# A change to a kernel

A Trainium2 kernel in raw Bass. Each change is traced through the code before it is run; then its result is given, and at the end why.

## The inputs

From the reference program:

~~~python
kernel_name = 'mk_xattn_ffn_d1_seqx_r4_f78b94'
~~~

The reference program's inputs, by name, type and shape:

~~~text
x: float32 [4, 512, 256]
ctx_1024: float32 [4, 1024, 256]
mask_BxS2_ik0: int32 [4, 1024]
L0_xattn_w_q: float32 [256, 256]
L0_xattn_w_k: float32 [256, 256]
L0_xattn_w_v: float32 [256, 256]
L0_xattn_w_o: float32 [256, 256]
L0_ffn_ln1_weight: float32 [256]
L0_ffn_ln1_bias: float32 [256]
L0_ffn_ln2_weight: float32 [256]
L0_ffn_ln2_bias: float32 [256]
L0_ffn_qkv_weight: float32 [384, 256]
L0_ffn_proj_weight: float32 [256, 256]
L0_ffn_router_weight: float32 [8, 256]
L0_ffn_moe_w1: float32 [8, 256, 512]
L0_ffn_moe_w2: float32 [8, 512, 256]
~~~

## The kernel

This version passes the check below. Parts that the changes do not touch are left out, as marked.

~~~python
import numpy as np
import collections
import concourse.bass as bass
from concourse import mybir
from contextlib import ExitStack
F32 = mybir.dt.float32
F32R = mybir.dt.float32r
BF16 = mybir.dt.bfloat16
I32 = mybir.dt.int32
U32 = mybir.dt.uint32
ALU = mybir.AluOpType
ACT = mybir.ActivationFunctionType
AX = mybir.AxisListType
P = 128
B, SQ, SK, D = 4, 512, 1024, 256
H, DK = 16, 16
KC = D // P
QT, KT = SQ // P, SK // P
NT = B * QT
EPS = 1e-5
MASKED = -10000.0
PAIRS = 4
UNITS = 2 * B
QUADS = 2 * UNITS
GROUPS = QUADS * KT
R_MASK = 3 * DK
R_MAX = R_MASK + 1
R_ALL = R_MAX + 2
HALF = 64
AHEAD = 4
LEAD = 3
def final(order, *begin):
    return next(j for j in reversed(order) if j[:len(begin)] == begin)
def attention_order():
    def maxes(quad):
        return [("max", quad, hp, qt, kh) for hp in range(2) for qt in range(QT) for kh in range(2)] + [("nm", quad), ("mxt", quad)]
    before = [("rate", 0), ("xn", 0), ("w", "q"), ("c", 0, 1), ("w", "k"), ("mask", 0), ("xT", 0), ("k", 0, 1, 0), ("k", 0, 1, 1), ("rope", 0, 1), ("c", 0, 0),
              ("q", 0, 0), ("q", 0, 1), ("rope", 0, 2), ("k", 0, 0, 0), ("k", 0, 0, 1), ("rope", 0, 0), ("w", "v"), ("w", "o")]
    before += [("v", 0, g, n) for g in range(2) for n in range(2)]
    before += [("rate", 1), ("c", 1, 0), ("k", 1, 0, 0), ("k", 1, 0, 1), ("rope", 1, 0), ("c", 1, 1)] + maxes(0)
    before += [*maxes(1)[:2], ("k", 1, 1, 0), *maxes(1)[2:AHEAD], ("k", 1, 1, 1), ("rope", 1, 1)]
    timed = []
    for b in range(B):
        g, t = 32 * b, b + 1
        if t < B:
            timed += [(max(g - 3.5, 0), ("xn", t)), (g + (0.5 if b else 2.5), ("xT", t))]
            timed += [(g + x, ("q", t, n // 2, n % 2)) for n, x in enumerate((3, 4, 6, 7) if b else (4, 5, 6, 7))] + [(g + 7.5, ("rope", t, 2))]
            timed += [(g + 13.2 + n, ("v", t, n // 4, n // 2 % 2, n % 2)) for n in range(8)]
        if t + 1 < B:
            timed += [(g + 16.5, ("c", t + 1, 0)), (g + 20.5, ("c", t + 1, 1))]
            timed += [(g + 21.2 + n, ("k", t + 1, n // 4, n // 2 % 2, n % 2)) for n in range(8)] + [(g + 24.5, ("rope", t + 1, 0)), (g + 28.5, ("rope", t + 1, 1))]
        if b > 0:
            timed += [(g + 2.2, ("oT", b - 1))] + [(g + x, ("oP", b - 1, n // 2, n % 2)) for n, x in enumerate((8, 10, 11, 12))]
    for quad in range(QUADS - 1):
        timed.append((8 * quad + 9.1, ("out", quad)))
    timed += [(GROUPS - 12.8, ("oT0", B - 1)), (GROUPS - 9.5, ("oP0", B - 1))]
    for quad in range(1, QUADS):
        first, last = max(8 * (quad - 1) - LEAD, 0), 8 * quad - LEAD
        todo = maxes(quad)[AHEAD if quad == 1 else 0:]
        timed += [(first + (last - first) * n / (len(todo) - 2), j) for n, j in enumerate(todo[:-2])] + [(last - 0.01, todo[-2]), (last + 0.1, todo[-1])]
    timed.sort(key=lambda x: x[0])
    late = 1 + max(int(t) for t, j in timed if j[0] in ("max", "nm", "mxt"))
    def steps_of(g):
        here = [j for t, j in timed if int(t) == g]
        tops, rest = [[j for j in here if (j[0] == "max") == is_max] for is_max in (True, False)]
        if g >= late:
            return [("job", ("pair", g)), ("score", 4 * g + 2), ("score", 4 * g + 3), ("weigh", g - 1)] + [("job", j) for j in rest]
        steps = [("score", 4 * g)] + [("job", j) for j in tops[:1]] + [("score", 4 * g + 1)] + [("weigh", g - 1)] * (g > 0)
        steps += [("score", 4 * g + 2)] + [("job", j) for j in tops[1:2]] + [("score", 4 * g + 3)]
        return steps + [("job", j) for j in tops[2:] + rest]
    steps = [steps_of(g) for g in range(GROUPS)]
    after = [("moments", 0), ("warm", GROUPS), ("out", QUADS - 1), ("warm", GROUPS + 1), ("oT1", B - 1), ("warm", GROUPS + 2), ("oP1", B - 1, 0), ("tile0", 0), ("oP1", B - 1, 1), ("warm", GROUPS + 3)]
    after += [("root0", 0), ("again0", 0), ("root0", 1), ("rates0", 0)]
    order = before + [j for now in steps for what, j in now if what == "job"] + after
    index = {j: n for n, j in enumerate(order)}
    assert len(index) == len(order)
    for b in range(1, B):
        assert index[("xT", b - 1)] < index[("xn", b)] and index[final(order, "q", b - 1)] < index[("xT", b)]
        assert all(index[final(order, "v", b - 1, g)] < index[("c", b, g)] for g in range(2))
        assert b < 2 or index[final(order, "oP", b - 2)] < index.get(("oT", b - 1), index.get(("oT0", b - 1)))
    return order, index, before, steps, after
SEAM = {GROUPS: 4, GROUPS + 1: 7, GROUPS + 2: 4, GROUPS + 3: 8}
FILL = 684
FILL_AT = range(5, 62)
def cross_attention(nc, ctx, io, xt, wide, narrow, values, ident, mv1, rates, split_dram, list_dram):
    order, index, before, group_steps, after = attention_order()
    def sb(name, shape, dt=F32):
        return ctx.enter_context(nc.sbuf_tensor(name, shape, dt))
    def sem(name):
        return ctx.enter_context(nc.semaphore(name))
    rate1, rate2, shift1, shift2 = rates
    w_hi = {w: sb(f"w{w}_hi", [P, KC, D], F32R) for w in "qkvo"}
    w_lo = {w: sb(f"w{w}_lo", [P, KC, D], F32R) for w in "qkvo"}
    tab = sb("tab", [P, 2, 2, 512])
    keep = [sb(f"keep{i}", [P, 512]) for i in range(2)]
    stats = sb("stats", [P, NT, 6])
    mv = sb("mv", [P, NT, 2])
    varc = sb("varc", [P, NT])
    std = sb("std", [P, NT])
    rstd = sb("rstd", [P, NT])
    xT_hi = sb("xT_hi", [P, KC, SQ], F32R)
    xT_lo = sb("xT_lo", [P, KC, SQ], F32R)
    craw = sb("craw", [P, KC, 512])
    c_hi = [sb(f"c_hi{i}", [P, KC, 512], F32R) for i in range(2)]
    c_lo = [sb(f"c_lo{i}", [P, KC, 512], F32R) for i in range(2)]
    turn_a = [sb(f"turn_a{i}", [P, 2, 512]) for i in range(2)]
    turn_b = [sb(f"turn_b{i}", [P, 2, 512]) for i in range(2)]
    qst = [sb(f"qst{i}", [P, PAIRS, SQ], F32R) for i in range(3)]
    kst = [sb(f"kst{i}", [P, PAIRS, SK], F32R) for i in range(3)]
    mx = [sb(f"mx{i}", [P, QT, 2, 2, 2]) for i in range(2)]
    nm = sb("nm", [P, QT, 2, 2])
    mh = [sb(f"mh{i}", [P, QT, 2, 2, 2], F32R) for i in range(2)]
    mxp, tiny = sb("mxp", [8, SQ]), sb("tiny", [P, 1])
    vaug = [sb(f"vaug{i}", [P, KT, H, DK + 1]) for i in range(2)]
    NP = 8
    probs = sb("probs", [P, NP, SQ])
    wraw = {w: probs[:, n, :].rearrange("p (k d) -> p k d", k=KC) for n, w in enumerate("qkvo")}
    turn_a.append(probs[:, 4:6, :])
    turn_b.append(probs[:, 6:8, :])
    outT = sb("outT", [P, SQ])
    ones = outT[0:2, :]
    rec = sb("rec", [P, 16])
    attn, xn = sb("attn", [P, QT, D]), sb("xn", [P, QT, D])
    aT_hi = sb("aT_hi", [P, KC, SQ], F32R)
    aT_lo = sb("aT_lo", [P, KC, SQ], F32R)
    mask_i, mask_s = attn[0:B * KT, 0, 0:P].bitcast(I32), attn[0:B * KT, 1, 0:P]
    q_dram = nc.dram_tensor("q_pieces", [B, 3, 2, P, SQ], F32, kind="Internal").ap()
    k_dram = nc.dram_tensor("k_pieces", [B, R_MAX, H, SK], F32, kind="Internal").ap()
    x_in = [sem(f"x_in{b}") for b in range(B)]
    w_in = {w: sem(f"w{w}_in") for w in "qkvo"}
    ident_in, mask_in = sem("ident_in"), sem("mask_in")
    tab_in = [sem(f"tab_in{i}") for i in range(2)]
    c_in, first_in, quad_in = sem("c_in"), sem("first_in"), sem("quad_in")
    ones_set, ones_in, mask_set = sem("ones_set"), sem("ones_in"), sem("mask_set")
    shut_out = [sem(f"shut_out{b}") for b in range(B)]
    keep_in = [sem(f"keep_in{i}") for i in range(2)]
    stack_in = [sem(f"stack_in{i}") for i in range(3)]
    split_in, split_out = [[sem(f"split_{n}{i}") for i in range(3)] for n in ("in", "out")]
    maxrow_in = [sem(f"maxrow_in{i}") for i in range(2)]
    turned_out = [sem(f"turned_out{i}") for i in range(3)]
    values_prepared, filled = sem("values_prepared"), sem("filled")
    var_set, std_set = sem("var_set"), sem("std_set")
    dve_step, pool_step = sem("dve_step"), sem("pool_step")
    pe_done, dve_done, act_done, pool_done = sem("pe_done"), sem("dve_done"), sem("act_done"), sem("pool_done")
    score_ready, exp_done, pv_done, outT_set = sem("score_ready"), sem("exp_done"), sem("pv_done"), sem("outT_set")
    BY_DVE = {("rope", 0, 2), ("rope", 0, 0)}
    def turned_by_dve(j):
        return ("rope", j[1], 2 if j[0] == "q" else j[2]) in BY_DVE
    def on_pe(j):
        return j[0] in ("xT", "q", "k", "v", "max", "mxt", "out", "oT", "oT0", "oT1", "oP", "oP0", "oP1", "warm")
    def on_act(j):
        return j[0] in ("w", "xT", "v", "mxt", "oT", "oT0", "oT1", "root0") or (j[0] in ("q", "k") and not turned_by_dve(j))
    def lo_by_pool(j):
        return j[0] == "c" and j[1] > 0 or j in (("w", "v"), ("w", "o"))
    def on_dve(j):
        return j[0] in ("xn", "xT", "max", "nm", "out", "oT", "oT0", "oT1", "oP", "oP1", "moments", "tile0", "again0", "rates0") or j in (("c", 0, 0), ("c", 0, 1)) or j in BY_DVE or (j[0] in ("q", "k") and turned_by_dve(j)) or (j[0] == "w" and not lo_by_pool(j))
    def on_pool(j):
        return lo_by_pool(j) or (j[0] == "rope" and j not in BY_DVE)
    def counted(mine):
        n, out = 0, {}
        for j in order:
            if mine(j):
                n += 1
                out[j] = n
        return out
    pe_no, act_no, dve_no, pool_no = counted(on_pe), counted(on_act), counted(on_dve), counted(on_pool)
    def in_ring(j):
        return j[0] in ("q", "k", "v", "mxt", "score", "oP") or j[0] == "out" and j[1] < QUADS - 1
    def emptied_by_act(j):
        return j[0] in ("v", "mxt") or j[0] in ("q", "k") and not turned_by_dve(j)
    ring = [j for j in before if in_ring(j)]
    for now in group_steps:
        ring += [("score", j) if what == "score" else j for what, j in now if what == "score" or what == "job" and in_ring(j)]
    ring_no = {j: n for n, j in enumerate(ring)}
    wide_slot, wide_before, held = {}, {}, None
    for j in order:
        if j[0] == "pair" or on_pe(j) and not in_ring(j) and j[0] != "warm":
            if j[0] == "oP1":
                wide_slot[j], wide_before[j] = held, None
                continue
            n = len(wide_slot) % 2 if held is None else 1 - held
            wide_slot[j] = n
            wide_before[j] = next((i for i in reversed(list(wide_slot)[:-1]) if wide_slot[i] == n), None)
            if j[0] == "oP0":
                held = n
    def by_pe(j):
        return pe_done, pe_no[j]
    def by_act(j):
        return act_done, act_no[j]
    def by_dve(j):
        return dve_done, dve_no[j]
    def by_pool(j):
        return pool_done, pool_no[j]
    def by_splitter(j):
        return by_pool(j) if lo_by_pool(j) else by_dve(j)
    def by_turner(j):
        return by_dve(j) if j in BY_DVE else by_pool(j)
    def last_of(*begin):
        return final(order, *begin)
    def pieces_of(j):
        return aT_hi if j[0] != "xT" else xT_hi, aT_lo if j[0] != "xT" else xT_lo
    def columns(h):
        return slice(D * h[0], D * h[0] + D) if h else slice(0, 512)
    def turned(j):
        return {"oT0": slice(0, 1), "oT1": slice(1, KC)}.get(j[0], slice(0, KC))
    def slot_of(j):
        return narrow[ring_no[j] % 3][:, :] if in_ring(j) else wide[wide_slot[j]]
    def emptied(j):
        if j[0] == "score":
            return exp_done, j[1] + 1
        if j[0] == "pair":
            return exp_done, 4 * j[1] + 2
        return by_act(j) if emptied_by_act(j) else by_dve(j)
    def slot_emptied(j):
        if in_ring(j):
            return emptied(ring[ring_no[j] - 3]) if ring_no[j] >= 3 else None
        return emptied(wide_before[j]) if wide_before[j] else None
    def score_bank(n):
        return wide[wide_slot["pair", n // 4]][:, n % 4, :] if ("pair", n // 4) in wide_slot and n % 4 < 2 else narrow[ring_no["score", n] % 3][:, :]
    def last_before(j, kinds):
        return next((i for i in reversed(order[:index[j]]) if i[0] in kinds), None)
    blocks = [j for j in order if j[0] == "rope"]
    in_sets = [j for j in blocks if j != ("rope", 0, 2)]
    def set_of(b, part):
        return 2 if (b, part) == (0, 2) else in_sets.index(("rope", b, part)) % 2
    def sets_stored(j):
        i = set_of(*j[1:])
        return turned_out[i], 48 * (1 if i == 2 else in_sets.index(j) // 2 + 1)
    def set_before(j):
        return in_sets[in_sets.index(j) - 2] if j in in_sets[2:] else None
    c_blocks = [(j[1], j[2]) for j in order if j[0] == "c" and j[1:] != (0, 0)]
    k_blocks = [j for j in blocks if j[2] < 2]
    def kept(j):
        n = k_blocks.index(j)
        return keep_in[n % 2], 16 * (n // 2 + 1)
    block = ctx.enter_context(nc.Block())
    @block.sync
    def _(sp):
        def load_x(b):
            sp.dma_start(xt[:, QT * b:QT * b + QT, :],
                         io["x"][SQ * b:SQ * b + SQ, :].rearrange("(t p) d -> p t d", p=P)).then_inc(x_in[b], 16)
        def load_context(b, g):
            n = c_blocks.index((b, g))
            if n > 0:
                sp.wait_ge(*by_splitter(("c", *c_blocks[n - 1])))
            sp.dma_start(craw[:, :, :], io["ctxT"][:, SK * b + 512 * g:SK * b + 512 * g + 512].rearrange("(k p) t -> p k t", p=P)).then_inc(c_in, 16)
        def load_keep(b, g):
            n = k_blocks.index(("rope", b, g))
            if n >= 2:
                sp.wait_ge(*by_turner(k_blocks[n - 2]))
            sp.dma_start(keep[n % 2][:, :].bitcast(I32), io["mask"].rearrange("(b k) p -> b (k p)", b=B)[b:b + 1, 512 * g:512 * g + 512].to_broadcast([P, 512])).then_inc(keep_in[n % 2], 16)
        def store_turned(b, part):
            sp.wait_ge(*by_turner(("rope", b, part)))
            i = set_of(b, part)
            for n, src in enumerate((turn_a, turn_a, turn_b) if part == 2 else (turn_a, turn_b, turn_a)):
                if part == 2:
                    dst = q_dram[b, n].rearrange("e p t -> p e t")
                else:
                    dst = k_dram[b, DK * n:DK * n + DK, :, 512 * part:512 * part + 512].rearrange("(e d) h t -> (d h) e t", e=2)
                sp.dma_start(dst, src[i][:, :, :]).then_inc(turned_out[i], 16)
        def stored(b, part):
            sp.wait_ge(*sets_stored(("rope", b, part)))
        def landed(u, heads):
            return quad_in if u == 0 and heads.start == 0 else stack_in[u % 3]
        def freed(u):
            if u >= 3:
                sp.wait_ge(score_ready, 64 * (u - 2))
        def load_queries(u, heads=slice(0, PAIRS)):
            b, c = divmod(u, 2)
            freed(u)
            stored(b, 2)
            q = q_dram[b].rearrange("a e (d c i h) t -> c i (a e d) h t", c=2, i=2, h=PAIRS)[c]
            for i in range(2):
                sp.dma_start(qst[u % 3][HALF * i:HALF * i + R_MASK, heads, :].bitcast(F32), q[i][:, heads, :]).then_inc(landed(u, heads), 16)
        def load_keys(u, heads=slice(0, PAIRS), parts=(0, 1)):
            b, c = divmod(u, 2)
            freed(u)
            for part in parts:
                stored(b, part)
            if c == 0:
                sp.wait_ge(shut_out[b], 16)
            tokens = slice(512 * parts[0], 512 * parts[-1] + 512)
            k = k_dram[b].rearrange("r (c i h) t -> c i r h t", c=2, i=2)[c]
            for i in range(2):
                sp.dma_start(kst[u % 3][HALF * i:HALF * i + R_MAX, heads, tokens].bitcast(F32), k[i][:, heads, tokens]).then_inc(landed(u, heads), 16)
        def load_table(half):
            sp.dma_start(tab[:, half, :, :], io["tab"][:, half]).then_inc(tab_in[half], 16)
        def load_max_rows(quad):
            u, h = quad // 2, 2 * (quad % 2)
            sp.wait_ge(*by_act(("mxt", quad)))
            for i in range(2):
                r = HALF * i
                sp.dma_start(qst[u % 3][r + R_MAX:r + R_ALL, h:h + 2, :].rearrange("a h t -> a (h t)").bitcast(F32),
                             mxp[4 * i:4 * i + 4, :]).then_inc(maxrow_in[quad % 2], 16)
# ... lines 295 to 349 left out
    def turn(engine, step, settle, b, part):
# ... lines 351 to 353 left out
        cos, sin = (tab[:, part % 2, n, :].unsqueeze(1).to_broadcast([P, 2, 512]) for n in range(2))
        if part < 2 and not taken:
            n = k_blocks.index(("rope", b, part))
            step(engine.tensor_scalar(keep[n % 2][:, :], keep[n % 2][:, :].bitcast(I32), 0.0, 0.0, ALU.is_equal, ALU.is_equal))
            settle()
            step(engine.tensor_tensor(a[:, :, :], a[:, :, :], keep[n % 2][:, :].unsqueeze(1).to_broadcast([P, 2, 512]), ALU.mult))
            settle()
        if part < 2 or not taken:
            step(engine.tensor_tensor(z[:, :, :], a[:, :, :], cos, ALU.mult))
            settle()
# ... lines 364 to 371 left out
    def lower(engine, lo, raw, hi):
        return engine.tensor_tensor(lo[:, :, :], raw[:, :, :], hi[:, :, :].bitcast(F32), ALU.subtract)
    @block.gpsimd
    def _(pool):
        steps = [0]
        def step(ins):
            steps[0] += 1
            ins.then_inc(pool_step, 1)
        def settle():
            pool.wait_ge(pool_step, steps[0])
        nc.gpsimd.memset(ones, 1.0).then_inc(ones_set, 1)
        pool.wait_ge(ones_set, 1)
# ... lines 384 to 391 left out
        for j in order:
            if not on_pool(j):
                continue
            if j[0] == "c":
# ... lines 396 to 417 left out
        def fetch(n):
            src, chunks, cols, _ = pieces[n]
            if n >= 3:
                pool.wait_ge(split_out[n % 3], 32 * (n // 3))
            dst = raws[n % 3][:, :, :].rearrange("p a b -> p (a b)")[:, 0:chunks * cols].rearrange("p (k n) -> p k n", k=chunks)
            pool.dma_start(dst, src.rearrange("(k p) n -> p k n", p=P)).then_inc(split_in[n % 3], 16)
# ... lines 424 to 440 left out
    def _(act):
        def load_weight(w):
            act.dma_start(wraw[w], io["w" + w].rearrange("(k p) n -> p k n", p=P)).then_inc(w_in[w], 16)
# ... lines 444 to 448 left out
        def fill(i):
            a, z = FILL * i, min(FILL * i + FILL, ROWS // P * WIDE)
            act.dma_start(list_dram.rearrange("(p a) c -> p (a c)", p=P)[:, a:z].bitcast(F32),
                          io["w1"].rearrange("e d f -> (e d f)").rearrange("(p n) -> p n", p=P)[:, 0:z - a]).then_inc(filled, 16)
        def job(j):
            kind = j[0]
            if kind == "rate":
                tiles = slice(0, QT) if j[1] == 0 else slice(QT, NT)
                act.wait_ge(var_set, j[1] + 1)
                nc.scalar.activation(std[:, tiles], varc[:, tiles], ACT.Sqrt).then_inc(std_set, 1)
            if not on_act(j):
                return
            if kind == "root0":
# ... lines 462 to 470 left out
            if kind in ("xT", "oT", "oT0", "oT1"):
                before_it = last_before(j, ("q",) if kind == "xT" else ("oP",))
                if before_it is not None:
                    act.wait_ge(*by_pe(before_it))
                dst, src = pieces_of(j)[0][:, turned(j), :], slot[:, turned(j), :]
# ... lines 476 to 496 left out
        def exponential(n):
            act.wait_ge(score_ready, n + 1)
            if n >= NP:
                act.wait_ge(pv_done, (n - NP) // 4 + 1)
            nc.scalar.activation(probs[:, n % NP, :], score_bank(n), ACT.Exp, scale=DK ** -0.5).then_inc(exp_done, 1)
        def exponential_of_pair(g):
            n = 4 * g
            act.wait_ge(score_ready, n + 2)
            act.wait_ge(pv_done, (n + 1 - NP) // 4 + 1)
            nc.scalar.activation(probs[:, n % NP:n % NP + 2, :], wide[wide_slot["pair", g]][:, :, :], ACT.Exp, scale=DK ** -0.5).then_inc(exp_done, 2)
        def take_out(quad):
            act.wait_ge(pv_done, 8 * (quad + 1))
            if quad >= 1:
                act.wait_ge(*by_pe(("out", quad - 1)))
            nc.scalar.activation(outT[:, :], values[:, :], ACT.Copy).then_inc(outT_set, 1)
        for j in before:
            job(j)
        act.wait_ge(ident_in, 16)
        nc.scalar.activation(tiny[:, :], ident[:, 0:1], ACT.Exp)
# ... lines 516 to 519 left out
        for g, now in enumerate(group_steps):
            if g in FILL_AT:
                fill(FILL_AT.index(g))
            for what, j in now:
                if what == "score":
                    exponential(j)
                elif what == "weigh" and j % 8 == 7:
                    take_out(j // 8)
                elif what == "job" and j[0] == "pair":
                    exponential_of_pair(g)
                elif what == "job":
                    job(j)
        take_out(QUADS - 1)
        nc.scalar.activation(tiny[:, :], ident[:, 0:1], ACT.Sqrt)
        for j in after:
            job(j)
        act.wait_ge(filled, 16 * len(FILL_AT))
    @block.vector
    def _(dve):
        steps = [0]
        def step(ins):
            steps[0] += 1
            ins.then_inc(dve_step, 1)
        def settle():
            dve.wait_ge(dve_step, steps[0])
        def statistics(i, batches):
            for b in batches:
# ... lines 547 to 558 left out
        def masks():
            dve.wait_ge(mask_in, 16)
            nc.vector.tensor_scalar(mask_s, mask_i, 0.0, MASKED * DK ** 0.5, ALU.is_equal, ALU.mult).then_inc(mask_set, 1)
        nc.vector.memset(values[:, :], 0.0).then_inc(values_prepared, 1)
        for j in order:
# ... lines 564 to 567 left out
            if kind == "mask":
                masks()
                continue
            if not on_dve(j):
                continue
            if on_pe(j):
# ... lines 574 to 626 left out
            elif kind == "max":
                quad, hp, qt, kh = j[1:]
                last = nc.vector.tensor_reduce(mx[quad % 2][:, qt, :, hp, kh], slot[:, :, :], axis=AX.X, op=ALU.max)
            elif kind == "nm":
                quad = j[1]
                dve.wait_ge(*by_dve(("max", quad, 1, QT - 1, 1)))
                step(nc.vector.tensor_reduce(nm[:, :, :, :], mx[quad % 2][:, :, :, :, :], axis=AX.X, op=ALU.max, negate=True))
                settle()
                if quad >= 2:
                    dve.wait_ge(*by_pe(("mxt", quad - 2)))
                step(nc.vector.tensor_copy(mh[quad % 2][:, :, :, 0, :], nm[:, :, :, :]))
                settle()
                last = nc.vector.tensor_tensor(mh[quad % 2][:, :, :, 1, :], nm[:, :, :, :], mh[quad % 2][:, :, :, 0, :].bitcast(F32), ALU.subtract)
            elif kind == "out":
                b, first = j[1] // 4, 64 * (j[1] % 4)
# ... lines 642 to 686 left out
    def _(pe):
        pe.wait_ge(ident_in, 16)
        def product(out, left, right):
            passes = [(a, c, k) for a, c in ((0, 0), (0, 1), (1, 0)) for k in range(KC)]
            for n, (a, c, k) in enumerate(passes):
                last = nc.tensor.matmul(out, left(a, k), right(c, k), start=n == 0, stop=n == len(passes) - 1)
            return last
        def weight(w, cols=slice(0, D)):
            return lambda a, k: (w_hi, w_lo)[a][w][:, k, cols]
        def transposed(kind, cols):
            return lambda a, k: pieces_of((kind,))[a][:, k, cols]
        def context(g, cols):
            return lambda a, k: (c_hi, c_lo)[a][g][:, k, cols]
# ... lines 700 to 728 left out
        def part(slot, k, t, a, c):
            return nc.tensor.matmul(slot[:, t // 2, D * (t % 2):D * (t % 2) + D], (aT_hi, aT_lo)[a][:, k, P * t:P * t + P], (w_hi, w_lo)[c]["o"][:, k, :],
                                    start=(k, t % 2, a, c) == (0, 0, 0, 0), stop=(k, t % 2, a) == (1, 1, 1))
        def pair(g):
            if slot_emptied(("pair", g)):
                pe.wait_ge(*slot_emptied(("pair", g)))
            score(4 * g)
            score(4 * g + 1)
        def job(j):
            if j[0] == "pair":
                pair(j[1])
            if not on_pe(j):
                return
            kind = j[0]
# ... lines 743 to 759 left out
            elif kind == "max":
# ... lines 761 to 766 left out
                for i in (1, 0):
                    r = HALF * i
                    last = nc.tensor.matmul(slot[:, i, :], qst[u % 3][r:r + R_MAX, h, P * qt:P * qt + P],
                                            kst[u % 3][r:r + R_MAX, h, 512 * kh:512 * kh + 512], start=True, stop=True)
            elif kind == "mxt":
                pe.wait_ge(*by_dve(("nm", j[1])))
                for qt in range(QT):
                    last = nc.tensor.transpose(slot[0:8, P * qt:P * qt + P],
# ... lines 775 to 796 left out
            last.then_inc(pe_done, 1)
        def score(n):
            g, hq = divmod(n, 4)
            u, quad, kt = g // 16, g // 8, g % 8
            h, r = 2 * (quad % 2) + hq // 2, HALF * (hq % 2)
            if kt == 0 and hq == 0:
                pe.wait_ge(maxrow_in[quad % 2], 32 * (quad // 2 + 1))
            if ("score", n) in ring_no and slot_emptied(("score", n)):
                pe.wait_ge(*slot_emptied(("score", n)))
            nc.tensor.matmul(score_bank(n), kst[u % 3][r:r + R_ALL, h, P * kt:P * kt + P],
                             qst[u % 3][r:r + R_ALL, h, :], start=True, stop=True).then_inc(score_ready, 1)
# ... lines 808 to 821 left out
        for j in before:
            job(j)
        for now in group_steps:
            for what, j in now:
                if what == "score":
                    score(j)
                elif what == "weigh":
                    weigh(j)
                else:
                    job(j)
        weigh(GROUPS - 1)
        for j in after:
            job(j)
E_, F, EH = 8, 512, 4
FC = F // P
REP = H // EH
QKV = D + 2 * EH * DK
LEAST = -3.4028234663852886e38
TOKENS = B * SQ
TILES = 2 * TOKENS // P + E_ - 1
ROWS = (E_ - 1) * TOKENS + TILES * P
WIDE = D + 2
FAR = 1 << 24
def second_block_order():
    work = {"firstd": ("DVE", 0.75), "moments": ("DVE", 1.8), "root": ("ACT", 0.25), "again": ("DVE", 0.8), "rates": ("DVE", 0.8), "first": ("ACT", 2.1), "T": ("PE", 0.5), "yout": ("ACT", 0.75),
            "qkv": ("PE", 1.5), "qkvout": ("ACT", 0.5), "score": ("DVE", 0.0, 1.45, 2.0, 2.5), "top": ("DVE", 0.95), "exps": ("ACT", 0.4), "shares": ("DVE", 1.45), "v0": ("ACT", 0.45),
            "mix": ("DVE", 0.0, 0.75, 1.0, 1.25), "ao": ("PE", 0.5, 1.0, 1.5, 2.0), "aout": ("ACT", 0.6), "keep": ("ACT", 2.1), "proj": ("PE", 1.0), "hadd": ("DVE", 0.75), "res": ("POOL", 1.4),
            "stats": ("DVE", 1.2, 1.5), "rn": ("DVE", 0.45), "n2": ("ACT", 1.1), "n2d": ("DVE", 0.75), "twin": ("ACT", 1.05), "ids": ("DVE", 0.2), "T2": ("PE", 0.5), "full2": ("ACT", 0.8), "router": ("PE", 1.3),
            "gates": ("DVE", 2.75), "rexp": ("ACT", 0.25), "rank": ("PE", 0.8), "place": ("DVE", 1.8), "scatter": ("POOL", 10.3)}
    favour = {"ao": 3, "router": 3, "T2": -8, "T": 5, "moments": -8, "shares": 20, "gates": 5, "full2": 12, "twin": -8, "rexp": -12, "rn": -5, "n2d": 5, "stats": -8, "firstd": 3, "place": -8, "res": 8, "v0": 12, "score": -8, "keep": 20, "exps": -12, "rank": -5, "hadd": -5, "qkv": 3, "rates": 20, "first": 12, "qkvout": -8, "proj": 3, "root": -20, "n2": -8}
    tables = {"root": "root", "exps": "exp", "rexp": "exp"}
    needs = {("firstd", 0): [], ("moments", 0): [], ("root", 0, 0): [("moments", 0)], ("again", 0): [("root", 0, 0)], ("root", 0, 1): [("again", 0)], ("rates", 0): [("root", 0, 1)]}
    def add(item, *after):
        needs[item] = [i for i in after if i[1] >= 0]
    for j in range(QT):
# ... lines 857 to 864 left out
        for s in range(B):
            add(("qkv", j, s), ("yout", j, KC - 1), ("qkvout", j - (s < 2), (s + 2) % B))
            add(("qkvout", j, s), ("qkv", j, s), ("mix", j - 2, B - 1), ("v0", j - 2))
            if s > 0:
                add(("score", j, s), ("qkvout", j, s), ("qkvout", j, s - 1), ("ao", j - 1, s))
                add(("mix", j, s), ("shares", j))
            add(("ao", j, s), ("mix", j, s) if s > 0 else ("v0", j), ("aout", j - 1, KC - 1))
# ... lines 872 to 875 left out
        add(("v0", j), ("qkvout", j, 0), ("ao", j - 1, 0))
        add(("top", j), *(("score", j, s) for s in range(1, B)))
        add(("exps", j), ("top", j))
        add(("shares", j), ("exps", j))
# ... lines 880 to 897 left out
    def cost_of(i):
        costs = work[i[0]][1:]
        return costs[i[2]] if len(costs) > 1 else costs[0]
    def until(n, i):
        return {"scatter": 2.4, "res": 2.6}.get(n[0], 0.25) if work[i[0]][0] != "POOL" else 0.1
    def urgency(i):
        return to_end[i] - 6 * i[1] + favour.get(i[0], 0)
# ... lines 905 to 909 left out
    def listed(slack):
        free, began, ended, table = collections.Counter(), {}, {}, "root"
        while len(ended) < len(needs):
            ready = [i for i in needs if i not in ended and all(n in ended for n in needs[i]) and (turn_of[i] is None or turn_of[i] in ended)]
            begins = {i: max([free[work[i[0]][0]] + 1.5 * (tables.get(i[0], table) != table)] + [ended[n] + until(n, i) for n in needs[i]]) for i in ready}
            soonest = min(ready, key=lambda i: (begins[i], -urgency(i)))
            engine = work[soonest[0]][0]
            item = max((i for i in ready if work[i[0]][0] == engine and begins[i] <= begins[soonest] + slack), key=urgency)
            table = tables.get(item[0], table)
            began[item] = begins[item]
            free[engine] = ended[item] = began[item] + cost_of(item)
        return began
    began = listed(0.2)
    return sorted(needs, key=lambda i: began[i])
def second_block(nc, ctx, io, xt, wide, narrow, values, w1, w2, split_dram, ident, lncol, mv1, rates, list_dram, out, table, keep, far, y_first, y_in):
# ... lines 925 to 927 left out
    def sb(name, shape, dt=F32):
        return ctx.enter_context(nc.sbuf_tensor(name, shape, dt))
    def sem(name):
        return ctx.enter_context(nc.semaphore(name))
# ... lines 932 to 949 left out
    SLOT = (0, 1, 3, 6)
# ... lines 951 to 965 left out
    before, farther, shorter = (prod[:, i:i + 2, :].rearrange("p s d -> p (s d)")[:, 0:TILES * (E_ - 1)].rearrange("p (n e) -> p n e", e=E_ - 1) for i in (0, 2, 4))
# ... lines 967 to 982 left out
    LOAD_BEHIND = [("n2", j) for j in range(QT)] + [("twin", j) for j in range(QT)] + [("full2", j, 0) for j in range(QT)]
    ON_PE = ("T", "qkv", "ao", "proj", "T2", "router", "rank")
    ON_ACT = ("root", "first", "yout", "qkvout", "exps", "v0", "aout", "keep", "n2", "twin", "full2", "rexp")
    ON_DVE = ("moments", "again", "rates", "score", "top", "shares", "mix", "hadd", "stats", "rn", "gates", "place", "ids", "firstd", "n2d")
    def counted(kinds):
        n, out = 0, {}
        for item in order:
            if item[0] in kinds:
                n += 1
                out[item] = n
        return out
    pe_no, act_no, dve_no = counted(ON_PE), counted(ON_ACT), counted(ON_DVE)
    def by_pe(*item):
        return pe_done, pe_no[item]
    def by_act(*item):
        return act_done, act_no[item]
    def by_dve(*item):
        return dve_done, dve_no[item]
    def group_rows(j, tokens, a):
        return qkvs[j % 2][:, tokens, a:a + EH * DK].unsqueeze(2)
    def keys(j, s):
        return group_rows(j, slice(0, s + 1), D).to_broadcast([P, s + 1, REP, EH * DK])
    def values_of(j, tokens):
        return group_rows(j, tokens, D + EH * DK)
    def first_bank(j, k):
        return T2_bank if j < 2 and k == 1 else T_bank
    def turned_bank(j, k):
        return T_bank if (j, k) == (QT - 1, 1) else T2_bank
    def by_turn(a):
        return a.rearrange("p t (r e) -> p t r e", r=REP)
# ... lines 1013 to 1015 left out
        def load_expert(e):
            for i, (hi, lo) in enumerate((w1, w2)):
                for n, dst in enumerate((hi, lo)):
                    sp.dma_start(dst[:, e, :, :].rearrange("p k n -> p (k n)").bitcast(F32), split_dram[("w1", "w2")[i]][e][n]).then_inc(expert_in, 16)
# ... lines 1020 to 1066 left out
        def load_table_for_next(item):
            if tabled.index(item) + 1 < len(tabled):
                comes = tabled[tabled.index(item) + 1][0]
                if (comes == "root") != (item[0] == "root"):
                    nc.scalar.activation(tiny[:, tabled.index(item):tabled.index(item) + 1], ident[:, 0:1], ACT.Sqrt if comes == "root" else ACT.Exp)
# ... lines 1072 to 1155 left out
    def _(dve):
        steps = [0]
        def step(ins):
            steps[0] += 1
            ins.then_inc(dve_step, 1)
        def settle():
            dve.wait_ge(dve_step, steps[0])
        def per_tile(a, n):
            return a.unsqueeze(2).to_broadcast([P, B, n])
        def over_tiles(a):
            return a.unsqueeze(1).to_broadcast([P, B, E_])
        def over_keys(a):
            return a.unsqueeze(2).to_broadcast([P, B - 1, B, H])
# ... lines 1169 to 1171 left out
        for item in order:
            kind = item[0]
            if kind not in ON_DVE:
                continue
            if own > 0:
# ... lines 1177 to 1198 left out
            elif kind == "rates":
# ... lines 1200 to 1205 left out
                last = nc.vector.scalar_tensor_tensor(out=shift2[:, 1:, :], in0=mv1[:, 1:, :, 0], scalar=-1.0, in1=rate2[:, 1:, :], op0=ALU.mult, op1=ALU.mult)
            elif kind == "score":
                j, s = item[1:]
                part = prod[:, SLOT[s]:SLOT[s] + s + 1, :]
# ... lines 1210 to 1350 left out
    def _(pe):
        def product(dst, rows, cols, w):
            for k in range(KC):
                last = nc.tensor.matmul(dst, rows[:, k, cols], w[:, k, :], start=k == 0, stop=k == KC - 1)
            return last
        def token_tile(s):
            return slice(P * s, P * s + P)
        def keep_clock(bank, products):
            for i in range(products):
                nc.tensor.matmul(bank[:, 0:P], ident[:, :], ident[:, :], start=True, stop=True)
        for item in order:
            kind = item[0]
            if kind not in ON_PE:
                continue
            j = item[1]
# ... lines 1366 to 1434 left out
EARLY = 2
WARM_END, WARM_LANDED, WARM_FIRST = 45, 12, 8
WARM = {("T2", 3, 0): 22, ("router", 3): 3, ("T", 0, 0): 4, ("qkv", 0, 0): 6, ("qkv", 1, 0): 8}
SLOTS = 8
LANES = 4
PIECES = 6
def experts_block(nc, ctx, wide, narrow, values, w1, w2, ident, lncol, list_dram, out, table, keep, far, y_first, y_in):
    (w1_hi, w1_lo), (w2_hi, w2_lo) = w1, w2
    def sb(name, shape, dt=F32):
        return ctx.enter_context(nc.sbuf_tensor(name, shape, dt))
    def sem(name):
        return ctx.enter_context(nc.semaphore(name))
# ... lines 1447 to 1461 left out
    def rows(n):
        return y_first[:, n, :] if n < EARLY else y_rest[:, n - EARLY, :]
    def add_of(n):
        return landed[n % LANES], 16 * (n // LANES + 1)
    block = ctx.enter_context(nc.Block())
    @block.sync
    def _(sp):
        for n in range(EARLY, TILES):
            start = sp.value_load(table[0:1, 1, n:n + 1], min_val=0, max_val=ROWS - P)
            if n >= SLOTS:
                sp.wait_ge(y_in[n % SLOTS], 16 * (n // SLOTS))
            sp.dma_start(rows(n).bitcast(U32), list_dram[bass.ds(start, P), :]).then_inc(y_in[n % SLOTS], 16)
        for n in range(TILES - LANES, TILES):
            sp.wait_ge(*add_of(n))
# ... lines 1476 to 1491 left out
        def split_y(n):
            act.wait_ge(y_turned, n + 1)
            if n >= 2:
                act.wait_ge(up_done, n - 1)
            for k in range(KC):
                affine = {"scale": lncol[:, 2, k:k + 1], "bias": lncol[:, 3, k:k + 1]}
                nc.scalar.activation(yT[n % 2][:, k, :], y_banks[n % 2][:, k, :], ACT.Identity, **affine)
                last = nc.scalar.activation(yT_hi[n % 2][:, k, :], y_banks[n % 2][:, k, :], ACT.Identity, **affine)
            last.then_inc(y_hi_set, 1)
        def gelu(n):
            act.wait_ge(up_done, n + 1)
            if n >= 2:
                act.wait_ge(h_turned, n - 1)
            nc.scalar.activation(act_out[n % 2][:, :], up_banks[n % 2], ACT.Gelu_apprx_tanh).then_inc(gelu_set, 1)
        def split_h(n):
            act.wait_ge(h_turned, n + 1)
            if n >= 2:
                act.wait_ge(down_done, n - 1)
            nc.scalar.activation(hT_hi[n % 2][:, :, :], h_banks[n % 2], ACT.Copy).then_inc(h_hi_set, 1)
# ... lines 1511 to 1521 left out
        def mask(n):
            dve.wait_ge(y_in[n % SLOTS], 16 * (n // SLOTS + 1))
            nc.vector.tensor_tensor(rows(n).bitcast(I32), rows(n).bitcast(I32), keep[:, n:n + 1].to_broadcast([P, WIDE]), ALU.bitwise_and).then_inc(kept, 1)
            dve.wait_ge(kept, n + 1)
            nc.vector.tensor_tensor(token[:, n:n + 1], rows(n)[:, D:D + 1].bitcast(U32), far[:, n:n + 1], ALU.bitwise_or).then_inc(token_set, 1)
        def split_y(n):
            dve.wait_ge(y_hi_set, n + 1)
            nc.vector.tensor_tensor(yT_lo[n % 2][:, :, :], yT[n % 2][:, :, :], yT_hi[n % 2][:, :, :].bitcast(F32), ALU.subtract).then_inc(y_lo_set, 1)
        def split_h(n):
            dve.wait_ge(h_hi_set, n + 1)
            nc.vector.tensor_tensor(hT_lo[n % 2][:, :, :], h_banks[n % 2], hT_hi[n % 2][:, :, :].bitcast(F32), ALU.subtract).then_inc(h_lo_set, 1)
        def weigh(n):
            dve.wait_ge(down_done, n + 1)
            dve.wait_ge(token_set, n + 1)
            if n >= PIECES:
                dve.wait_ge(*add_of(n - PIECES))
            nc.vector.tensor_scalar(res[n % PIECES][:, :], down_banks[n % 2], rows(n)[:, D + 1:D + 2], None, ALU.mult).then_inc(res_set, 1)
# ... lines 1539 to 1554 left out
        def turn_y(n):
            pe.wait_ge(kept, n + 1)
            if n >= 2:
                pe.wait_ge(y_lo_set, n - 1)
            for k in range(KC):
                last = nc.tensor.transpose(y_banks[n % 2][:, k, :], rows(n)[:, P * k:P * k + P], ident[:, :])
            last.then_inc(y_turned, 1)
        def load(n):
            return pe.value_load(table[0:1, 0, n:n + 1], min_val=0, max_val=E_ - 1)
        def up(n, e):
            pe.wait_ge(y_hi_set, n + 1)
            if n >= 2:
                pe.wait_ge(gelu_set, n - 1)
            for i, (a, w) in enumerate(((yT_hi, w1_hi), (yT_hi, w1_lo), (yT_lo, w1_hi))):
                if a is yT_lo:
                    pe.wait_ge(y_lo_set, n + 1)
                for k in range(KC):
                    last = nc.tensor.matmul(up_banks[n % 2], a[n % 2][:, k, :], w[:, bass.ds(e, 1), k, :].rearrange("p e n -> p (e n)"),
                                            start=(i, k) == (0, 0), stop=(i, k) == (2, KC - 1))
            last.then_inc(up_done, 1)
        def turn_h(n):
            pe.wait_ge(gelu_set, n + 1)
            if n >= 2:
                pe.wait_ge(h_lo_set, n - 1)
            for f in range(FC):
                last = nc.tensor.transpose(h_banks[n % 2][:, f, :], act_out[n % 2][:, P * f:P * f + P], ident[:, :])
            last.then_inc(h_turned, 1)
        def down(n, e):
            pe.wait_ge(h_hi_set, n + 1)
            if n >= 2:
                pe.wait_ge(res_set, n - 1)
            for i, (a, w) in enumerate(((hT_hi, w2_hi), (hT_hi, w2_lo), (hT_lo, w2_hi))):
                if a is hT_lo:
                    pe.wait_ge(h_lo_set, n + 1)
                for f in range(FC):
                    last = nc.tensor.matmul(down_banks[n % 2], a[n % 2][:, f, :], w[:, bass.ds(e, 1), f, :].rearrange("p e n -> p (e n)"),
                                            start=(i, f) == (0, 0), stop=(i, f) == (2, FC - 1))
            last.then_inc(down_done, 1)
# ... lines 1593 to 1605 left out
def tables():
# ... lines 1607 to 1615 left out
    return {"tab": np.ascontiguousarray(turn), "ident": np.eye(P, dtype=np.float32), "iota": np.tile(experts, (P, 1)),
            "region": np.tile(TOKENS * experts, (P, 1)), "below": np.where(rows[:, None] < rows[None, :], one, np.uint16(0)),
            "every": np.full((P, P), one), "tokid": np.ascontiguousarray(tokid), "steps39": np.tile(np.arange(TILES, dtype=np.float32), (P, 1)), "lane": rows[:, None], "turns": np.tile(16.0 * ((np.arange(TILES, dtype=np.float32) - 1) // LANES), (P, 1)).astype(np.float32),
            "upto": np.tile((experts[None, :, None] >= experts[None, None, :]).astype(np.float32), (P, 1, 1))}
def program(nc, io, out):
    with ExitStack() as ctx:
        xt = ctx.enter_context(nc.sbuf_tensor("xt", [P, NT, D], F32))
        wide = [ctx.enter_context(nc.psum_tensor(f"wide{i}", [P, 2, 512], F32)) for i in range(2)]
        narrow = [ctx.enter_context(nc.psum_tensor(f"narrow{i}", [P, 512], F32)) for i in range(3)]
        values = ctx.enter_context(nc.psum_tensor("values", [P, 512], F32))
        ident = ctx.enter_context(nc.sbuf_tensor("ident", [P, P], F32))
        mv1 = ctx.enter_context(nc.sbuf_tensor("mv1", [P, QT, B, 2], F32))
        rates = [ctx.enter_context(nc.sbuf_tensor(n, [P, QT, B], F32)) for n in ("rate1", "rate2", "shift1", "shift2")]
        split_dram = {}
        for n in ("w1", "w2"):
            split_dram[n] = [[nc.dram_tensor(f"{n}_{half}{e}", [P, KC * F], F32, kind="Internal").ap() for half in ("hi", "lo")] for e in range(E_)]
        list_dram = nc.dram_tensor("list_rows", [ROWS, WIDE], U32, kind="Internal").ap()
        with ExitStack() as part:
            cross_attention(nc, part, io, xt, wide, narrow, values, ident, mv1, rates, split_dram, list_dram)
        w1 = [ctx.enter_context(nc.sbuf_tensor(f"w1_{n}", [P, E_, KC, F], F32R)) for n in ("hi", "lo")]
        w2 = [ctx.enter_context(nc.sbuf_tensor(f"w2_{n}", [P, E_, FC, D], F32R)) for n in ("hi", "lo")]
        table = ctx.enter_context(nc.sbuf_tensor("table", [1, 3, TILES], I32))
        keep = ctx.enter_context(nc.sbuf_tensor("keep", [P, TILES], I32))
        far = ctx.enter_context(nc.sbuf_tensor("far", [P, TILES], U32))
        y_first = ctx.enter_context(nc.sbuf_tensor("y_first", [P, EARLY, WIDE], F32))
        y_in = [ctx.enter_context(nc.semaphore(f"y_in{i}")) for i in range(SLOTS)]
        lncol = ctx.enter_context(nc.sbuf_tensor("lncol", [P, 4, KC], F32))
# ... lines 1643 to 1646 left out
def kernel(**inputs):
# ... lines 1648 to 1650 left out
    T = np.ascontiguousarray
# ... lines 1652 to 1667 left out
    io = {n: nc.dram_tensor("in_" + n, v.shape, mybir.dt.from_np(v.dtype), kind="ExternalInput").ap() for n, v in arrays.items()}
    out = nc.dram_tensor("out", (B * SQ, D), F32, kind="ExternalOutput").ap()
# ... lines 1670 to 1673 left out
~~~

## The check

Each version is built for the chip and then run in the instruction-level simulator with its race detector on. The run must end, and the outputs must be finite and agree with the reference within bounds. A version can fail by a data race, a semaphore race, a deadlock, NaN or inf, wrong values, a read of memory that it has not written, or a refusal by the build. The simulator fills memory that was never written with NaN and refuses most reads of bytes that still belong to an earlier tile.

## Change 1, to the kernel above

~~~diff
--- before.py
+++ after.py
@@ -66,8 +66,9 @@
         if g >= late:
             return [("job", ("pair", g)), ("score", 4 * g + 2), ("score", 4 * g + 3), ("weigh", g - 1)] + [("job", j) for j in rest]
         steps = [("score", 4 * g)] + [("job", j) for j in tops[:1]] + [("score", 4 * g + 1)] + [("weigh", g - 1)] * (g > 0)
+        steps += [("job", j) for j in rest if j[0] not in ("nm", "mxt")]
         steps += [("score", 4 * g + 2)] + [("job", j) for j in tops[1:2]] + [("score", 4 * g + 3)]
-        return steps + [("job", j) for j in tops[2:] + rest]
+        return steps + [("job", j) for j in tops[2:] + [j for j in rest if j[0] in ("nm", "mxt")]]
     steps = [steps_of(g) for g in range(GROUPS)]
     after = [("moments", 0), ("warm", GROUPS), ("out", QUADS - 1), ("warm", GROUPS + 1), ("oT1", B - 1), ("warm", GROUPS + 2), ("oP1", B - 1, 0), ("tile0", 0), ("oP1", B - 1, 1), ("warm", GROUPS + 3)]
     after += [("root0", 0), ("again0", 0), ("root0", 1), ("rates0", 0)]
~~~

### Trace

1. The diff has one hunk, in `steps_of(g)`, with two edits.
 - Added line: `rest` jobs other than `nm`/`mxt` (xn, xT, q, k, v, c, rope, out, oT, oP, oT0) now stand after `("weigh", g-1)` and before `("score", 4g+2)`.
 - Return line: only `tops[2:]` and `nm`/`mxt` remain at the group's end.
 - Indirectly changed: `order`, `index`, `ring_no` (narrow slots), `wide_slot`, `wide_before` and the `pe_no`, `act_no` and `dve_no` counts. No shape, operand or allocation changes.

2. Does the branch `g >= late` change? For quad 15, `last` = 8*15-3 = 117, so `mxt` is at 117.1 and `late` = 118. Groups 118..127 return the old list. `oP0` is at 128-9.5 = 118.5, in that branch, while `oT0` at 115.2 moves. `n = len(wide_slot) % 2` depends only on the count of wide jobs before the first hold. That count is unchanged at group 118, so the pair slots and `held` are unchanged.

3. Trips by hand. Group 0 has xn(1) at 0 and maxes of quad 1: score 0, max, score 1, xn(1), score 2, max, score 3. Group 13 has v(1,0,0,0) at 13.2 and mxt(2) at 13.1: v now precedes mxt. Group 21 likewise puts k(2,0,0,0) at 21.2 before mxt(3). In group 115, oT0 precedes the second max. Nothing is dropped or doubled, because the two filters are complements, so `len(index) == len(order)` holds.

4. Do the asserts hold? They compare only xT, xn, q, v, c, oP and oT/oT0. All are in the moved set and keep their sorted order. For example v(1,0,·,·) ends at 16.2 before c(2,0) at 16.5, and v(1,1,·,·) ends at 20.2 before c(2,1) at 20.5. They pass.

5. Narrow ring: do the banks still match across engines? `ring` is built from `group_steps`, PE walks the same list, and `score_bank`/`slot_of` read `ring_no`. In group 4 the ring runs score 16, score 17, q(1,0,0), score 18, score 19. The q job waits on its third predecessor, score 15: `exp_done` >= 16. Score 18 waits on score 16, `exp_done` >= 17. Score 19 waits on score 17. Score 20 waits on q, through `by_act`. Each wait names the slot's last reader, recomputed from the new order.

6. Could this cycle between PE and ACT? ACT walks the same steps: exp 16, exp 17, the q copy, exp 18. DVE and Pool walk `order`, which is flattened from those steps. The printed PE/ACT/DVE waits each name an earlier item: exp n waits for `pv_done` of weigh(n//4-2), and weigh(g-1) uses exponentials of the previous group. No printed wait points forward.

7. Is `out` too early? out(0) is in group 9; `take_out(0)` runs at weigh(7), in group 8. take_out(1), in group 16, waits for PE's out(0), in group 9. oT(0) is at 34.2, after out(3) at 33.1. For oT0, chunk 0 needs quads 12 and 13, and out(13) is at 113.1 < 115.2. These orders are kept.

8. Wide slots: xT or oT now comes before the second max. PE order, `wide_before` and `dve_no` all derive from `order`. A following max waits `emptied(wide_before)`, which for xT is `by_dve`. DVE's wait for ACT's reading of xT is in left-out lines, and the diff does not touch them.

9. `values` and `vaug`: weigh accumulates in its own bank, and the moved matmuls go to narrow or wide banks, so no `start` flag clears its bits. v(t) writes `vaug[t % 2]` from 32(t-1)+13; the old readers ended with weigh(32(t-1)-1), in group 32(t-1). The next readers start in group 32t+1.

10. nm/mxt: all maxes still precede `nm`, which is in group 8q-4, and mxt follows in group 8q-3. `load_max_rows` waits on mxt, and score 32q comes three groups later. SP's issue order is left out. The only jobs that passed mxt are v and k steps whose context blocks were split groups before (c at 16.5, k at 21.2). `freed(u)` needs scores through group 16(u-2)-1, and the group-15 v jobs do not need that load. No cycle shows in the printed code.

11. Weighing: the reorder flows through tables shared by all engines. The riskiest new access is the q/k/v product written in a narrow bank between score 4g+1 and score 4g+2. `return emptied(ring[ring_no[j] - 3])` closes it. The residual risk is the left-out SP list and the left-out job waits. The forecast is a pass.

Verdict before the run: it passes the check (chance of passing: 85 in 100).

### Result

The version passed the check. It also gave the right result on a Trainium2 chip.

## Why change 1 passed

A near version deadlocked:

~~~text
DeadlockException: Deadlock detected!
simulate(): machine quiescent with 52 timeline(s) still parked — deadlock:
  core 0 I-133: parked on SemWait { wait: SyncWait { sync_type: semaphore, id: 146, ant_name: Some("act_done"), wait_mode: sem_ge_imm, wait_value: Some(20), wait_reg: None }, receive_overhead_ns: 0 }
  core 0 I-2698: parked on SemWait { wait: SyncWait { sync_type: semaphore, id: 145, ant_name: Some("dve_done"), wait_mode: sem_ge_imm, wait_value: Some(48), wait_reg: None }, receive_overhead_ns: 7 }
[cut]
~~~

From that version to this one:

~~~diff
--- before.py
+++ after.py
@@ -67,6 +67,7 @@
             return [("job", ("pair", g)), ("score", 4 * g + 2), ("score", 4 * g + 3), ("weigh", g - 1)] + [("job", j) for j in rest]
         steps = [("score", 4 * g)] + [("job", j) for j in tops[:1]] + [("score", 4 * g + 1)] + [("weigh", g - 1)] * (g > 0)
-        steps += [("job", j) for j in tops[2:] + rest]
-        return steps + [("score", 4 * g + 2)] + [("job", j) for j in tops[1:2]] + [("score", 4 * g + 3)]
+        steps += [("job", j) for j in rest if j[0] not in ("nm", "mxt")]
+        steps += [("score", 4 * g + 2)] + [("job", j) for j in tops[1:2]] + [("score", 4 * g + 3)]
+        return steps + [("job", j) for j in tops[2:] + [j for j in rest if j[0] in ("nm", "mxt")]]
     steps = [steps_of(g) for g in range(GROUPS)]
     after = [("moments", 0), ("warm", GROUPS), ("out", QUADS - 1), ("warm", GROUPS + 1), ("oT1", B - 1), ("warm", GROUPS + 2), ("oP1", B - 1, 0), ("tile0", 0), ("oP1", B - 1, 1), ("warm", GROUPS + 3)]
~~~

The easiest break is `nm` against its own maxima on the vector queue. The code says `dve.wait_ge(*by_dve(("max", quad, 1, QT - 1, 1)))`, and both items are issued by the same engine in `order`, so the last max must come first. For quad 1, the 12 remaining maxima fall at 5n/12. Group 4 holds two of them (4.17 and 4.58), and `nm` is at 4.99.

The near version put `tops[2:] + rest`, with `nm` inside, before `tops[1:2]`, which is that last max. Counting `on_dve` jobs there gives `nm` number 47 and the last max number 48. The message shows a wait for `dve_done` 48: the vector engine waits for an instruction behind its own wait. The other printed wait, `act_done` 20, is by count `("mxt", 1)`, so likely `load_max_rows(1)` held up downstream.

In the passing version the filter `j[0] not in ("nm", "mxt")` keeps both kinds out of the early slot, and the return line puts them after `tops[1:2]` and `tops[2:]`. The last max is then number 47 and `nm` number 48. The other jobs moved early name earlier items in their printed waits, and the ring predecessors are recomputed from the new order.

The trace in hindsight. Step 10 decided it, with "all maxes still precede `nm`, which is in group 8q-4", but it stated this without counting the maxima in that group or quoting the wait in `nm`. Step 6 gave the general rule without testing this pair.

Step 3 is false in its group 0 trip: "score 0, max, score 1, xn(1), score 2, max, score 3". Quad 1 has maxima at 0, 0.42 and 0.83, so a third max follows score 3.

Steps 8 and 10 left doubts on unprinted lines, DVE's wait for ACT on xT and SP's issue order. The simulator run and the correct chip result show no failure there; they do not prove those lines.

To carry over. When jobs are reordered within a group of this kind of static schedule, check each job that waits on its own engine's count, here `nm` on the last `max`, and number both in the new order.
